# A change to a kernel

A Trainium2 kernel in raw Bass. Each change is traced through the code before it is run; then its result is given, and at the end why.

## The inputs

From the reference program:

~~~python
kernel_name = 'mk_vit_tower_d2_tok_img768_r4_566277'
~~~

The reference program's inputs, by name, type and shape:

~~~text
x: float32 [32, 3, 96, 96]
L0_tok_W: float32 [192, 768]
L0_tok_b: float32 [192]
L0_attn_W_q: float32 [192, 192]
L0_attn_W_k: float32 [192, 192]
L0_attn_W_v: float32 [192, 192]
L0_ffn_input_ids: int32 [1, 512]
L0_ffn_gate_w: float32 [192, 8]
L0_ffn_gate_bias: float32 [8]
L0_ffn_w1: float32 [8, 192, 768]
L0_ffn_w2: float32 [8, 768, 192]
L0_ffn_w3: float32 [8, 192, 768]
L0_ffn_w1s: float32 [192, 768]
L0_ffn_w2s: float32 [768, 192]
L0_ffn_w3s: float32 [192, 768]
L1_attn_Wq: float32 [192, 192]
L1_attn_Wk: float32 [192, 192]
L1_attn_Wv: float32 [192, 192]
L1_attn_Wu: float32 [192, 192]
L1_attn_Wg: float32 [36, 192]
L1_attn_Wo: float32 [192, 192]
L1_attn_prior_mu: float32 [1, 1, 12, 16]
L1_attn_prior_log_tau: float32 [1, 1, 12, 1]
L1_ffn_shared_gate: float32 [192, 384]
L1_ffn_shared_up: float32 [192, 384]
L1_ffn_shared_down: float32 [384, 192]
L1_ffn_routed_gate: float32 [3, 192, 384]
L1_ffn_routed_up: float32 [3, 192, 384]
L1_ffn_routed_down: float32 [3, 384, 192]
L1_ffn_router_w: float32 [192, 3]
L1_ffn_routing_bias: float32 [3]
~~~

## The kernel

This version passes the check below. Parts that the changes do not touch are left out, as marked.

~~~python
from contextlib import ExitStack
import concourse.bass as bass
from concourse import mybir
F32 = mybir.dt.float32
F32R = mybir.dt.float32r
I32 = mybir.dt.int32
ALU = mybir.AluOpType
ACT = mybir.ActivationFunctionType
AX = mybir.AxisListType
IMAGES, CHANNELS, SIDE, PATCH = 32, 3, 96, 16
SEQ = (SIDE // PATCH) ** 2
TOK = IMAGES * SEQ
D = 192
P = 128
TILES = TOK // P
CH = 3
CHW = TOK // CH
# ... lines 18 to 22 left out
BATCHES = [(0, 4), (4, 8), (8, GROUPS)]
# ... lines 24 to 29 left out
E0, F0 = 8, 768
E1, F1 = 3, 384
E1P = 4
PICKS = 2
WT = 256
# ... lines 35 to 39 left out
NWA = 3 * D + E0 + E1P
EPS = 1e-5
LN_TILES = (((0, 4), (4, 7), (7, 9)),) + (((0, 3), (3, 6), (6, 9)),) * 3
# ... lines 43 to 48 left out
SHARED_AT = ((4, 0), (4, 1), (5, 0), (5, 1), (6, 0), (6, 1), (4, 0), (4, 1), (5, 0))
SHARED_ADD = ((0, 2, 4), (2, 4, 5), (4, 6, 6), (6, 8, 4), (8, 9, 5))
TAIL = WORKS + 1
TAIL_AT = ((6, 0), (6, 1), (7, 0))
TAIL_ADD = ((6, 8, 6), (8, 9, 7))
AHEAD = 2
BACK = ((0, 2, 3), (2, 3, 4), (3, 5, 7), (5, 6, 1), (6, 8, 6), (8, 9, 3))
# ... lines 56 to 70 left out
R_GB = R_TOKB + D
R_RB = R_GB + E0
R_MU = R_RB + E1P
R_TAU = R_MU + D
NROWS = R_TAU + HEADS
# ... lines 76 to 82 left out
OUT_ORDER = [(k, n) for c in range(CH) for k, n in [("t", g) for g in range(*BATCHES[c])] +
             [("f", t) for t in range(3 * c, 3 * c + 3)]]
OUT_BANKS = [7] * 7 + [(6, 7)[i % 2] for i in range(7, 20)]
OUTPUT = [(k, n, OUT_BANKS[i], next((OUT_ORDER[j] for j in range(i - 1, -1, -1) if OUT_BANKS[j] == OUT_BANKS[i]),
                                    None)) for i, (k, n) in enumerate(OUT_ORDER)]
OUT_AT = {7: (0, 1, 2), 8: (3, 4, 5), 9: (6,)}
class Moe:
    def __init__(self, experts, width):
        self.works = experts + 1
        self.width = width
        self.fc = width // P
        self.cols = 4 * width + self.fc * D
        self.pieces = 4 + 2
MOE0, MOE1 = Moe(E0, F0), Moe(E1, F1)
# ... lines 97 to 107 left out
def tower(nc, patches, tokw, consts, rows, wa, l1w, wo, moe0w, moe0d, moe1w, xs, ys, out):
    xs = nc.dram_tensor("marked_rows", (SLOTS, XW1), F32, kind="Internal").ap()
    ys = ys.rearrange("w s d -> (w s) d")
    with ExitStack() as ctx:
# ... lines 112 to 115 left out
        bank = [ctx.enter_context(nc.psum_tensor(f"bank{i}", [P, 512], F32)) for i in range(8)]
# ... lines 117 to 123 left out
        row = sb("row", [P, NROWS])
# ... lines 125 to 141 left out
        comb1 = sb("comb1", [P, TILES, E1])
# ... lines 143 to 150 left out
        rt = [sb(f"rt{i}", [P, TILES * E0]) for i in range(6)]
# ... lines 152 to 167 left out
        with r1a:
# ... lines 169 to 192 left out
            with ExitStack() as s:
                A0 = dict(s=[sb(f"a0s{b}", [P, CHW], F32, s) for b in range(2)],
                          t=[sb(f"a0t{b}", [P, CHW], F32, s) for b in range(2)],
                          h=[sb(f"a0h{b}", [P, MOE0.fc, CHW], F32, s) for b in range(2)])
# ... lines 197 to 199 left out
        with r1b:
# ... lines 201 to 213 left out
            for b in range(2):
                W1.append(dict(
                    stage=sb(f"stage1{b}", [P, MOE1.cols], F32, r1b),
# ... lines 217 to 241 left out
        rt1_z, rt1_b, rt1_p = sem("rt1_z"), sem("rt1_b"), sem("rt1_p")
# ... lines 243 to 248 left out
        ld_g = [sem(f"ld_g{c}") for c in range(CH)]
# ... lines 250 to 259 left out
        (l1_mu, l1_cen, l1_csq, l1_var, l1_std, l1_hr, l1_on, l1_oT, l1_oTc, l1_f, l1_h) = (
# ... lines 261 to 266 left out
        def wcols2(a, b):
            return (slice(0, P), slice(a, b))
# ... lines 269 to 274 left out
        PBLK = [(2 * j, min(2 * j + 2, TILES)) for j in range(5)]
        @block.sync
        def _(sp):
            sp.dma_start(tokw_sb[:], tokw).then_inc(ld_tokw, 16)
            for j, (t0, t1) in enumerate(PBLK):
                a, b = t0 * P * PATCH_K, t1 * P * PATCH_K
                sp.dma_start(patch[:, a:b], patches[:, a:b]).then_inc(ld_patch[j], 16)
                if j == 0:
                    sp.dma_start(row[:], rows).then_inc(ld_row, 16)
# ... lines 284 to 337 left out
            for c in range(CH):
                for j in range(PICKS):
                    a = SPARE + j * TOK + c * CHW
                    sp.dma_start(G[:, 3 * c:3 * c + 3, j, :], ys[a:a + CHW, :].rearrange(
                        "(t p) d -> p t d", p=P)).then_inc(ld_g[c], 16)
            sp.wait_ge(ln_var, 3 * CH)
            for n in range(MOE1.works):
                if n >= 2:
                    sp.wait_ge(moe_sems[1]["w_lo"], MOE1.pieces * (n - 1))
                sp.dma_start(W1[n % 2]["stage"][:], moe1w[n]).then_inc(ld_stage1[n % 2], 16)
            last = (MOE1.works - 1) * TILES
            for c in range(CH):
                sp.wait_ge(moe_sems[1]["acc_done"], last + 3 * (c + 1))
                sp.dma_start(out.rearrange("(t p) d -> p t d", p=P)[:, 3 * c:3 * c + 3, :],
                             H[:, 3 * c:3 * c + 3, :]).then_inc(stored, 16)
            sp.wait_ge(stored, 16 * CH)
        def moe_pe(pe, m, W, A, S, n, odd, first, between={}):
            FC = m.fc
            def gate_up(c):
                if first:
                    pe.wait_ge(ln_lo, 20 + 2 * c)
                if c == 0:
                    pe.wait_ge(S["w_lo"], n * m.pieces + m.pieces)
                for fc in range(FC):
                    par = ((3 * odd + c) * FC + fc) % 2
                    if not (first and c == 0 and fc < 2):
                        pe.wait_ge(S["h_ready"], n * (3 * FC) + (c * FC + fc - 1))
                    for mat, bk in ((0, par), (1, 2 + par)):
                        w = W[odd]
                        ts = terms((w["h"][:], w["l"][:], w["t"][:]),
                                   (slice(0, P), mat, slice(fc * P, fc * P + P)), slice(c * CHW, c * CHW + CHW))
                        for i, (x, wt) in enumerate(ts):
                            last = nc.tensor.matmul(bank[bk][:, 0:CHW], wt, x, start=(i == 0), stop=(i == 4))
                    last.then_inc(S["gu_ready"], 1)
            def down(nn, o, c):
                q = (o * 3 + c) % 2
                pe.wait_ge(S["hl_ready"], nn * (3 * FC) + (c + 1) * FC)
                for t in range(3):
                    d = 9 * nn + 3 * c + t
                    if d >= 4:
# ... lines 378 to 385 stand in the diff
                    for fc in range(FC):
                        hh, hl = A["hh"][q][:, fc, cols], A["hl"][q][:, fc, cols]
                        for lhs, rhs in ((hh, w["dh"]), (hh, w["dl"]), (hl, w["dh"])):
                            last = nc.tensor.matmul(bank[4 + d % 4][:, 0:D], lhs, rhs[:, fc, :],
                                                    start=(k == 0), stop=(k == 3 * FC - 1))
                            k += 1
                    last.then_inc(S["down_ready"], 1)
            gate_up(0)
            if not first:
                down(n - 1, 1 - odd, 2)
            if 0 in between:
                between[0]()
            gate_up(1)
            if 1 in between:
                between[1]()
            down(n, odd, 0)
            gate_up(2)
            if 2 in between:
                between[2]()
            down(n, odd, 1)
            return down
        def split_hi_piece(m, W, odd, i):
            w, F = W[odd], m.width
            if i < 4:
                mat, two = i // 2, i % 2
                src = w["stage"][:, (2 * mat + two) * F:(2 * mat + two + 1) * F]
                return src, (w["t"] if two else w["h"])[:, mat, :]
            a, b = ((0, m.fc - 1), (m.fc - 1, m.fc))[i - 4]
            src = w["stage"][:, 4 * F + a * D:4 * F + b * D].rearrange("p (f d) -> p f d", d=D)
            return src, w["dh"][:, a:b, :]
        def split_lo_piece(m, W, odd, i):
            w, F = W[odd], m.width
            src, hi = split_hi_piece(m, W, odd, i)
            if i < 4:
                mat, two = i // 2, i % 2
                if two:
                    t = w["t"][64:P, mat, :]
                    return src[64:P], t, t
                return src, hi, w["l"][:, mat, :]
# ... lines 425 to 433 left out
        def moe_weights_pool(pool, m, W, S, n, odd, pieces=None):
# ... lines 435 to 440 left out
        def moe_act(act, m, W, A, S, L, n, odd, first, last, n_pairs, between={}):
            FC = m.fc
            for c in range(CH):
                for fc in range(FC):
# ... lines 445 to 449 left out
                    nc.scalar.activation(A["s"][par][:], bank[par][:, 0:CHW], ACT.Silu).then_inc(S["silu_ready"], 1)
# ... lines 451 to 483 left out
        def moe_dve(dve, m, A, S, n, odd, first, weight, before, between={}):
            FC = m.fc
            for c in range(CH):
                for fc in range(FC):
# ... lines 488 to 493 left out
                    nc.vector.tensor_tensor(A["hf"][par][:], bank[2 + par][:, 0:CHW], A["s"][par][:],
# ... lines 495 to 501 left out
                elif c > 0:
# ... lines 503 to 509 left out
        def e_operands(n, c, w, cols):
            ws = [w["h"][cols], w["l"][cols], w["h"][cols], w["t"][cols], w["t"][cols]]
            if c is not None:
                xc = slice(c * CHW, (c + 1) * CHW)
# ... lines 514 to 520 left out
        def e_silu(fc, width, routed):
            return bank[gate_bank(fc, True)][:, 0:width] if routed else A0["s"][fc % 2][:, 0:width]
        def e_gate_up(pe, u, n, par, c, these=range(MOE0.fc)):
            width = WT if c is None else CHW
# ... lines 525 to 528 left out
            for fc in these:
# ... lines 530 to 532 left out
                elif not (isinstance(n, int) and n == 1 and fc == 2):
# ... lines 534 to 536 left out
                for mat in range(2):
                    for i, (x, w) in enumerate(e_operands(par, c, W0[par], (slice(0, P), mat,
                                                                            slice(fc * P, fc * P + P)))):
                        b = 2 + fc % 2 if mat else gate_bank(fc, c is None)
                        last = nc.tensor.matmul(bank[b][:, 0:width], w, x, start=(i == 0), stop=(i == 4))
                last.then_inc(S0["gu_ready"], 1)
        def e_down(pe, u, qpar, n, par, shared, loaded, these=range(MOE0.fc)):
            pe.wait_ge(S0["h_ready"], u + these[-1] + 1)
            pe.wait_ge(ld_w2[par], loaded)
            for t in range(3 if shared else 2):
                if shared:
                    at, side = TAIL_AT[t] if n == TAIL else SHARED_AT[u // FC0 * 3 + t]
                    dst = bank[at][:, side * D:(side + 1) * D]
                    if u == 2 * FC0 and side == 0:
                        pe.wait_ge(S0["acc_done"], at - 3)
# ... lines 552 to 563 left out
        def e_rows(pe, n, at, loaded):
            pe.wait_ge(ld_x[at], loaded)
# ... lines 566 to 569 left out
            for half in range(2):
                for t in range(WT // P):
                    last = nc.tensor.transpose(bank[6][:, half * WT + t * P:half * WT + (t + 1) * P],
                                               XR[at][:, t, half * P:(half + 1) * P], ident)
# ... lines 574 to 583 left out
        def e_split_low(engine, eng, n, par, parts=range(4)):
# ... lines 585 to 597 left out
        def e_act(act, u, width, following, rows, between={}, these=range(MOE0.fc)):
            routed = width == WT
            for fc in these:
# ... lines 601 to 603 left out
                nc.scalar.activation(e_silu(fc, width, routed), bank[gate_bank(fc, routed)][:, 0:width],
# ... lines 605 to 616 left out
        def e_clip(dve, u, fc, width):
            dve.wait_ge(S0["gu_ready"], u + (fc + 1))
            if width == CHW and not (u == 0 and fc < 2):
                dve.wait_ge(S0["h_ready"], u + (fc - 1))
            nc.vector.tensor_scalar(A0["t"][fc % 2][:, 0:width], bank[2 + fc % 2][:, 0:width], LIMIT, -LIMIT,
                                    ALU.min, ALU.max).then_inc(S0["clip_ready"], 1)
        def e_product(dve, u, qpar, fc, width):
            dve.wait_ge(S0["silu_ready"], u + (fc + 1))
            dve.wait_ge(S0["clip_ready"], u + (fc + 1))
            nc.vector.scalar_tensor_tensor(out=A0["h"][qpar][:, fc, 0:width], in0=e_silu(fc, width, width == WT),
                                           scalar=SILU_LIMIT, in1=A0["t"][fc % 2][:, 0:width], op0=ALU.min,
                                           op1=ALU.mult).then_inc(S0["h_ready"], 1)
        def e_dve(dve, u, qpar, width, freed, rows, before, between={}, these=range(MOE0.fc)):
            if freed is not None:
                dve.wait_ge(S0["down_ready"], freed)
            for fc in these:
                e_clip(dve, u, fc, width)
                e_product(dve, u, qpar, fc, width)
# ... lines 635 to 645 left out
        def e_acc(dve, t0, t1, at, ready):
            dve.wait_ge(S0["down_ready"], ready)
            nc.vector.tensor_tensor(H[:, t0:t1, :], bank[at][:, 0:(t1 - t0) * D].rearrange("p (t d) -> p t d", d=D),
                                    H[:, t0:t1, :], ALU.add).then_inc(S0["acc_done"], 1)
# ... lines 650 to 656 left out
        def _(pe):
            def transposes(k, c):
# ... lines 659 to 661 left out
                t0, t1 = LN_TILES[k][c]
                for half in range(2):
                    for t in range(t0, t1):
# ... lines 665 to 667 left out
            def embed(j, tiles):
                t0, t1 = PBLK[j]
                if tiles[0] == t0:
                    pe.wait_ge(ld_patch[j], 16)
                n = (t1 - t0) * P
                pb = patch[:, t0 * P * PATCH_K:t1 * P * PATCH_K].rearrange("p (k n) -> p k n", n=n)
                for t in tiles:
# ... lines 675 to 678 left out
                if tiles[-1] == t1 - 1:
# ... lines 680 to 685 left out
            def project_qk(b, j):
                g0, g1 = BATCHES[b]
                n = (g1 - g0) * GW
                for i in range(4):
                    a, dst = i * HALF, ring(j + i)
                    for k, (x, w) in enumerate(terms(wa3, wcols2(a, a + HALF), slice(g0 * GW, g1 * GW))):
                        last = nc.tensor.matmul(dst[0:HALF, 0:n], w, x, start=(k == 0), stop=(k == 4))
                    last.then_inc(proj_done, 1)
            def project_v(b, j):
                for i, a in enumerate(range(*BATCHES[b], 2)):
                    dst = ring(j + i)
                    for g in range(a, min(a + 2, GROUPS)):
                        for k, (x, w) in enumerate(terms(wa3, wcols2(2 * D, 3 * D), slice(g * GW, (g + 1) * GW))):
                            last = nc.tensor.matmul(dst[0:GW, (g - a) * D:(g - a + 1) * D], x, w, start=(k == 0),
                                                    stop=(k == 4))
                    last.then_inc(proj_done, 1)
            def dots(b, projected):
                pe.wait_ge(proj_out, projected)
                g0, g1 = BATCHES[b]
                for g in range(g0, g1):
                    cols = slice(g * GW, (g + 1) * GW)
                    for half in range(2):
                        last = nc.tensor.matmul(bank[S_BANK[b]][0:GW, (g - g0) * GW:(g - g0 + 1) * GW],
                                                qT[:, half, cols], kT[:, half, cols], start=(half == 0),
                                                stop=(half == 1))
                last.then_inc(a0_s, 1)
            def turned(b):
                pe.wait_ge(a0_p, b + 1)
                g0, g1 = BATCHES[b]
                for g in range(g0, g1):
                    last = nc.tensor.transpose(bank[PT_BANK[b]][0:GW, (g - g0) * GW:(g - g0 + 1) * GW], Pm[:, g, :],
                                               ident[0:GW, 0:GW])
                last.then_inc(a0_pt, 1)
            def mixed(b, projected):
                pe.wait_ge(proj_out, projected)
                pe.wait_ge(a0_ptc, b + 1)
                g0, g1 = BATCHES[b]
                for half in range(2):
                    for g in range(g0, g1):
                        last = nc.tensor.matmul(bank[PV_BANK[b][half]][0:HALF, (g - g0) * GW:(g - g0 + 1) * GW],
                                                V[:, g, half * HALF:(half + 1) * HALF], PT[:, g, :],
                                                start=True, stop=True)
                    last.then_inc(a0_o, 1)
            def back(b):
                pe.wait_ge(a0_oc, 2 * b + 2)
                for t0, t1, at in BACK[2 * b:2 * b + 2]:
                    for t in range(t0, t1):
                        for half in range(2):
                            last = nc.tensor.transpose(
# ... lines 735 to 745 stand in the diff
            for j in range(3):
                embed(j, range(*PBLK[j]))
            embed(3, (6,))
            transposes(0, 0)
            embed(3, (7,))
            embed(4, (8,))
            pe.wait_ge(split_lo, 2)
            pe.wait_ge(pads, 4)
            pe.wait_ge(ln_lo, 2)
            project_qk(0, 0)
            transposes(0, 1)
            transposes(0, 2)
            dots(0, 4)
            project_v(0, 4)
            pe.wait_ge(ln_lo, 4)
            project_qk(1, 6)
            pe.wait_ge(ln_lo, 6)
            turned(0)
            dots(1, 10)
            mixed(0, 6)
            project_qk(2, 10)
            back(0)
            dots(2, 14)
            project_v(1, 14)
            turned(1)
            project_v(2, 16)
            mixed(1, 16)
            turned(2)
            transposes(1, 0)
            mixed(2, 18)
            back(1)
            back(2)
            pe.wait_ge(ln_lo, 8)
            e_gate_up(pe, 0, 0, 0, 0, range(1))
            pe.wait_ge(a0_add, 6)
            e_gate_up(pe, 0, 0, 0, 0, range(1, 2))
            router(3 * D, E0, range(0, 3), rt_z)
            transposes(1, 1)
            pe.wait_ge(ln_lo, 9)
            transposes(1, 2)
            pe.wait_ge(ln_lo, 10)
            router(3 * D, E0, range(3, 6), rt_z)
            pe.wait_ge(ln_lo, 12)
            router(3 * D, E0, range(6, 9), rt_z)
# ... lines 790 to 830 left out
            def chain(i):
# ... lines 832 to 848 left out
                elif kind == "et":
# ... lines 850 to 852 left out
                for g in range(g0, g1):
# ... lines 854 to 857 left out
                    elif kind == "et":
# ... lines 859 to 865 left out
            for g in range(GROUPS):
                if g == 2:
                    transposes(2, 1)
                elif g == 5:
                    pe.wait_ge(l1_out, 8)
                    transposes(2, 2)
                pe.wait_ge(ln_lo, 12 + 2 * -(-min((g + 1) * GW, TOK) // CHW) if g != 6 else 18)
                if g >= 3:
                    pe.wait_ge(l1_out, 2 * (g - 3) + 2)
                for half in range(2):
                    for i, (x, w) in enumerate(terms(l13, wcols2(half * L1H, (half + 1) * L1H),
                                                     slice(g * GW, (g + 1) * GW))):
# ... lines 878 to 917 left out
            def head_out(i):
                kind, n, b, used = OUTPUT[i]
                if i == 0:
                    pe.wait_ge(l1_read, len(CHAIN))
                if used is not None:
                    pe.wait_ge({"t": l1_oTc, "f": l1_h}[used[0]], used[1] + 1)
                if kind == "t":
                    pe.wait_ge(l1_on, BATCH_OF[n] + 1)
                    for half in range(2):
                        last = nc.tensor.transpose(bank[b][0:HALF, half * GW:(half + 1) * GW],
                                                   QK[:, n, 2 * D + half * HALF:2 * D + (half + 1) * HALF],
                                                   ident[0:GW, 0:GW])
                    last.then_inc(l1_oT, 1)
                else:
                    if n == 0:
                        pe.wait_ge(ld_wo, 16)
                    pe.wait_ge(l1_oTc, -(-(n + 1) * P // GW))
                    for half in range(2):
                        last = nc.tensor.matmul(bank[b][:, 0:D], OT[:, half, n * P:(n + 1) * P], wo_sb[:, half, :],
                                                start=(half == 0), stop=(half == 1))
                    last.then_inc(l1_f, 1)
            pe.wait_ge(l1_out, 2 * GROUPS)
            head_T(0)
            for g in range(GROUPS):
                outs = OUT_AT.get(g, ())
                if g + 1 < GROUPS:
                    head_T(g + 1)
                for i in outs[0:1]:
                    head_out(i)
                head_A(g)
                for i in outs[1:2]:
                    head_out(i)
                if g:
                    head_O(g - 1)
                for i in outs[2:3]:
                    head_out(i)
                for i in CHAIN_IN[g] if g < len(CHAIN_IN) else ():
                    chain(i)
            head_O(GROUPS - 1)
            transposes(3, 0)
            head_out(7)
# ... lines 959 to 975 stand in the diff
            def deviations(k, c):
                act.wait_ge(ln_var, 3 * k + c + 1)
                tc = slice(*LN_TILES[k][c])
                nc.scalar.activation(sd[:, tc], ve[:, tc], ACT.Sqrt).then_inc(ln_sd, 1)
            def high(k, c):
                act.wait_ge(ln_xt, 3 * k + c + 1)
                t0, t1 = LN_TILES[k][c]
                for x, b in zip((X01h, X2h), LN_BANKS[k][c]):
                    nc.scalar.activation(x[:, t0 * P:t1 * P], bank[b][:, 0:(t1 - t0) * P], ACT.Copy).then_inc(ln_hi, 1)
            def split_weights(s, wh, w2, n):
                act.wait_ge(ld_stage[s], 16)
                nc.scalar.activation(wh[:], W0[s]["stage"][:, 0:n], ACT.Copy).then_inc(split_hi, 1)
                nc.scalar.activation(w2[:], W0[s]["stage"][:, n:2 * n], ACT.Copy).then_inc(split_hi, 1)
            def projected_qk(b, i):
                g0, g1 = BATCHES[b]
                j = (0, 6, 10)[b] + i
                act.wait_ge(proj_done, j + 1)
                nc.scalar.activation((qT if i < 2 else kT)[:, i % 2, g0 * GW:g1 * GW],
                                     bank[RING[j % 3]][0:HALF, 0:(g1 - g0) * GW], ACT.Copy).then_inc(proj_out, 1)
            def projected_v(b, i):
                j = (4, 14, 16)[b] + i
                g = BATCHES[b][0] + 2 * i
                n = min(2, GROUPS - g)
                act.wait_ge(proj_done, j + 1)
                nc.scalar.activation(V[:, g:g + n, :], bank[RING[j % 3]][0:GW, 0:n * D].rearrange(
                    "p (g d) -> p g d", d=D), ACT.Copy).then_inc(proj_out, 1)
            def exponents(b):
                g0, g1 = BATCHES[b]
                act.wait_ge(a0_shift, b + 1)
                nc.scalar.activation(Pm[:, g0:g1, :], Pm[:, g0:g1, :], ACT.Exp,
                                     scale=float(D) ** -0.5).then_inc(a0_exp, 1)
            def turned_out(b):
                g0, g1 = BATCHES[b]
                act.wait_ge(a0_pt, b + 1)
                nc.scalar.activation(PT[:, g0:g1, :], bank[PT_BANK[b]][0:GW, 0:(g1 - g0) * GW].rearrange(
                    "p (g q) -> p g q", q=GW), ACT.Copy).then_inc(a0_ptc, 1)
            def mixed_out(b):
                g0, g1 = BATCHES[b]
# ... lines 1014 to 1058 left out
            def softplus():
                high(1, 2)
                for c in range(CH):
                    t0, t1 = LN_TILES[1][c]
                    act.wait_ge(ln_y, 3 + c + 1)
                    nc.scalar.activation(Y2[:, t0:t1, 0:D], Y[:, t0:t1, 0:D], ACT.Copy).then_inc(copied, 1)
                act.wait_ge(rt_neg, 1)
                nc.scalar.activation(rt[1][:], rt[1][:], ACT.Exp).then_inc(rt_e, 1)
                act.wait_ge(rt_u, 1)
                nc.scalar.activation(rt[3][:], rt[2][:], ACT.Ln).then_inc(rt_ln, 1)
                act.wait_ge(rt_sp, 1)
                nc.scalar.activation(rt[4][:], rt[3][:], ACT.Sqrt).then_inc(rt_sc, 1)
            e_act(act, 0, CHW, None, None, {1: softplus})
            e_act(act, FC0, CHW, None, None)
            for i in range(4):
                e_split_act(act, 1, 1, i, 32, None)
            e_act(act, 2 * FC0, CHW, None, None, these=range(AHEAD))
# ... lines 1076 to 1090 left out
            e_act(act, TAIL_U, CHW, None, None, these=range(AHEAD, FC0))
# ... lines 1092 to 1096 left out
            def exps(b):
# ... lines 1098 to 1101 left out
                cols = slice(g0 * GW, g1 * GW)
                nc.scalar.activation(sT[:, cols], sT[:, cols], ACT.Exp).then_inc(l1_ex, 1)
# ... lines 1104 to 1112 left out
            def head_copies(g):
                if g >= 2:
                    act.wait_ge(l1_A, 3 * (g - 1))
                elif g == 0:
# ... lines 1117 to 1120 left out
                for c in range(2):
                    ps = slice(64 * c, 64 * c + 64)
# ... lines 1123 to 1125 left out
                for c in range(2):
                    ps = slice(64 * c, 64 * c + 64)
# ... lines 1128 to 1166 left out
                project(g)
            exps(1)
            project(10)
            squares(1)
            roots(0)
            roots(1)
            head_copies(0)
            for g in range(GROUPS):
                outs = OUT_AT.get(g, ())
                if g in (6, 10):
                    head_deviations(g // 4 - 1)
                if g + 1 < GROUPS:
                    head_copies(g + 1)
                out_copies(outs[0:2])
                if g:
                    output_copy(g - 1)
                out_copies(outs[2:3])
                if g in (5, 9):
                    centred_squares(g // 4 - 1)
                if g == 3:
                    exps(2)
                j = g // 2 + 2
                if j < len(PAIRS):
                    (roots if g % 2 else squares)(j)
                if g == GROUPS - 1:
                    deviations(3, 0)
                for i in (g,) if g < GROUPS - 1 else (g, g + 1):
                    moe_weights_act(act, MOE1, W1, S1, ld_stage1, i // 6, i // 6, i % 6, None, 16)
            output_copy(GROUPS - 1)
            high(3, 0)
            out_copies(range(7, 14))
            centred_squares(2)
            deviations(3, 1)
            head_deviations(2)
            def turned_1():
                high(3, 1)
                out_copies(range(14, 20))
            def rooted_2():
                deviations(3, 2)
            def turned_2():
                high(3, 2)
            def sigmoids():
                act.wait_ge(rt1_b, 1)
                nc.scalar.activation(rt[4][:, 0:TILES * E1], rt[0][:, 0:TILES * E1], ACT.Sigmoid).then_inc(rt1_p, 1)
            for n in range(MOE1.works):
                moe_act(act, MOE1, W1, A1, S1, ld_stage1, n, n % 2, n == 0, n in (0, E1), 32,
                        {3: turned_1, 4: rooted_2, 6: turned_2, 9: sigmoids} if n == 0 else {})
            moe_high(act, MOE1, A1, S1, E1, E1 % 2, 3 * MOE1.fc - 1)
        @block.gpsimd
        def _(pool):
            nc.gpsimd.memset(zero[:, :, 0:D], 0.0).then_inc(zero_set, 1)
            pool.wait_ge(numbered, 2)
            pool.wait_ge(zero_set, 1)
            nc.gpsimd.tensor_copy(zero[:, :, D].bitcast(I32), spare[:]).then_inc(zero_set, 1)
            pool.wait_ge(zero_set, 2)
            for x in (X01h, X01l, X2h, X2l):
                nc.gpsimd.memset(x[:, TOK:XW].bitcast(F32), 0.0).then_inc(pads, 1)
            for s, (st, wh, wl, w2, n) in enumerate(((0, WAh, WAl, WA2, NWA), (1, L1h, L1l, L12, QKVG))):
                stage = W0[st]["stage"]
                pool.wait_ge(split_hi, 2 * s + 1)
                pool.wait_ge(*((split_lo, 2 * s) if s else (pads, 4)))
                nc.gpsimd.tensor_tensor(wl[:], stage[:, 0:n], wh[:].bitcast(F32), ALU.subtract).then_inc(split_lo, 1)
                pool.wait_ge(split_hi, 2 * s + 2)
                pool.wait_ge(split_lo, 2 * s + 1)
                nc.gpsimd.tensor_tensor(w2[64:P, :], stage[64:P, n:2 * n], w2[64:P, :].bitcast(F32),
                                        ALU.subtract).then_inc(split_lo, 1)
            pool.wait_ge(split_lo, 4)
            e_split_low(nc.gpsimd, pool, 0, 0)
            pool.wait_ge(zeroed, 16 * 4)
            pool.wait_ge(ln_xt, 6)
            pool.wait_ge(S0["w_lo"], 4)
            pool.wait_ge(copied, CH)
            for j, rows in enumerate((Y, Y2)):
                nc.gpsimd.tensor_scalar(rows[:, :, D].bitcast(I32), token[:], float(SPARE + j * TOK), None,
                                        ALU.add).then_inc(marked, 1)
                pool.wait_ge(marked, j + 1)
            pool.wait_ge(r_idx, 1)
            for t in range(TILES):
                for j, rows in enumerate((Y, Y2)):
                    nc.gpsimd.indirect_dma_start(
                        out=xs, out_offset=bass.IndirectOffsetOnAxis(ap=idx[:, j, t:t + 1], axis=0),
                        in_=rows[:, t, 0:XW1], in_offset=None).then_inc(scattered, 16)
            pool.wait_ge(scattered, 16 * PICKS * TILES)
            e_split_low(nc.gpsimd, pool, 2, 0)
            def send_home(n):
# ... lines 1252 to 1276 left out
            def rotate(j):
# ... lines 1278 to 1282 left out
                for i in range(2):
                    a, b = i * hh, (1 - i) * hh
                    table = const[0:GW, C_SIN + a:C_SIN + a + hh].unsqueeze(1).unsqueeze(1)
                    nc.gpsimd.tensor_tensor(B4[:, :, :, a:a + hh], src[:, :, :, b:b + hh],
                                            table.to_broadcast([GW, n, 2 * HEADS, hh]), ALU.mult).then_inc(l1_rb, 1)
# ... lines 1288 to 1291 left out
            def widen_keys(j):
# ... lines 1293 to 1297 left out
                for i in range(3):
                    f = CK[j % 2][:, i, 0:n, :] if i < 2 else rn[j % 2][:, 0:n, HEADS:2 * HEADS]
                    last = nc.gpsimd.tensor_tensor(
                        kw[j % 2][:, 0:n, :, i * HD:(i + 1) * HD],
                        QK[:, g0:g1, D:2 * D].rearrange("p g (h d) -> p g h d", d=HD),
                        f.unsqueeze(3).to_broadcast([GW, n, HEADS, HD]), ALU.mult)
                    last.then_inc(l1_kw if i == 2 else pool_step, 1)
            def head_norm(b, ready, factor, op, done):
# ... lines 1306 to 1308 left out
                nc.gpsimd.tensor_tensor(O, O, factor[:, g0:g1].unsqueeze(3).to_broadcast([GW, g1 - g0, HEADS, HD]),
# ... lines 1310 to 1341 left out
        def _(dve):
            own = Steps(dve, dve_step)
            def statistics(k, c):
                t0, t1 = LN_TILES[k][c]
                for t in range(t0, t1):
                    own.step(nc.vector.bn_stats(stat[:, t, :], H[:, t, :]))
                own.settle()
                for t in range(t0, t1):
                    own.step(nc.vector.bn_aggr(mv[:, t, :], stat[:, t, :]))
                own.settle()
                nc.vector.tensor_scalar(ve[:, t0:t1], mv[:, t0:t1, 1], EPS, None, ALU.add).then_inc(ln_var, 1)
            def normal(k, c):
                t0, t1 = LN_TILES[k][c]
                dve.wait_ge(ln_sd, 3 * k + c + 1)
                own.link(nc.vector.reciprocal(rstd[:, t0:t1], sd[:, t0:t1]))
                for t in range(t0, t1):
# ... lines 1358 to 1360 left out
                nc.vector.tensor_copy(Y[:, t0:t1, D:256], Y[:, t0:t1, P:D]).then_inc(ln_y, 1)
            def low(k, c):
                t0, t1 = LN_TILES[k][c]
                for i, (xl, xh) in enumerate(((X01l, X01h), (X2l, X2h))):
                    dve.wait_ge(ln_hi, 6 * k + 2 * c + i + 1)
                    nc.vector.tensor_tensor(xl[:, t0 * P:t1 * P], bank[LN_BANKS[k][c][i]][:, 0:(t1 - t0) * P],
                                            xh[:, t0 * P:t1 * P].bitcast(F32), ALU.subtract).then_inc(ln_lo, 1)
            def compare(keys, E):
                shape = [P, TILES, E, E]
                r = keys.rearrange("p (t e) -> p t e", e=E)
                other, mine = r.unsqueeze(2).to_broadcast(shape), r.unsqueeze(3).to_broadcast(shape)
# ... lines 1372 to 1376 left out
                own.link(nc.vector.tensor_tensor(k1, k1, low.unsqueeze(1).to_broadcast(shape), ALU.mult))
                own.link(nc.vector.tensor_tensor(k0, k0, k1, ALU.add))
                own.link(nc.vector.tensor_reduce(rt[5][:, 0:TILES * E].rearrange("p (t e) -> p t e", e=E), k0, AX.X,
                                                 ALU.add))
            def share(sc, E, comb_out, clip):
                rnk = rt[5][:, 0:TILES * E]
# ... lines 1383 to 1388 left out
                own.link(nc.vector.tensor_tensor(comb_out, rnk.rearrange("p (t e) -> p t e", e=E),
                                                 rsum[1][:].unsqueeze(2).to_broadcast([P, TILES, E]), ALU.mult))
            def pair(b, t0, t1):
                return bank[b][:, 0:(t1 - t0) * D].rearrange("p (t d) -> p t d", d=D)
# ... lines 1393 to 1401 left out
            bias = row[:, R_TOKB:R_TOKB + D].unsqueeze(1)
            nc.vector.tensor_scalar(tau[:], row[0:GW, R_TAU:R_TAU + HEADS], -50.0, 30.0, ALU.max,
                                    ALU.min).then_inc(l1_tau, 1)
            def prior():
                dve.wait_ge(l1_tau, 2)
                own.step(nc.vector.tensor_tensor(tmu[:].rearrange("p (h d) -> p h d", d=HD),
                                                 row[0:GW, R_MU:R_MU + D].rearrange("p (h d) -> p h d", d=HD),
                                                 tau[:].unsqueeze(2).to_broadcast([GW, HEADS, HD]), ALU.mult))
# ... lines 1410 to 1412 left out
            def embedded(j):
                t0, t1 = PBLK[j]
                dve.wait_ge(tok_done, j + 1)
                own.step(nc.vector.tensor_tensor(H[:, t0:t1, :], pair(j, t0, t1), bias.to_broadcast([P, t1 - t0, D]),
                                                 ALU.add))
            def shift(b):
# ... lines 1419 to 1422 left out
                own.link(nc.vector.tensor_tensor(
                    pm, bank[S_BANK[b]][0:GW, 0:n * GW].rearrange("p (g q) -> p g q", q=GW),
                    amask.unsqueeze(1).to_broadcast([GW, n, GW]), ALU.add))
                own.link(nc.vector.tensor_reduce(mx[:, g0:g1], pm, AX.X, ALU.max))
                nc.vector.tensor_tensor(pm, pm, mx[:, g0:g1].unsqueeze(2).to_broadcast([GW, n, GW]),
                                        ALU.subtract).then_inc(a0_shift, 1)
            def divide(b):
# ... lines 1430 to 1435 left out
                nc.vector.tensor_tensor(pm, pm, rr[:, g0:g1].unsqueeze(2).to_broadcast([GW, n, GW]),
                                        ALU.mult).then_inc(a0_p, 1)
            def attended(b):
                for i in range(2 * b, 2 * b + 2):
                    t0, t1, at = BACK[i]
                    dve.wait_ge(a0_back, i + 1)
                    nc.vector.tensor_tensor(H[:, t0:t1, :], pair(at, t0, t1), H[:, t0:t1, :],
# ... lines 1443 to 1479 left out
            z, e, u, l, sc = (rt[i][:] for i in range(5))
            def scores():
# ... lines 1482 to 1485 left out
                e_clip(dve, 0, 2, CHW)
# ... lines 1487 to 1497 left out
                e_clip(dve, 0, 3, CHW)
                dve.wait_ge(rt_sc, 1)
                own.link(nc.vector.tensor_tensor(
                    u.rearrange("p (t e) -> p t e", e=E0), sc.rearrange("p (t e) -> p t e", e=E0),
                    row[:, R_GB:R_GB + E0].unsqueeze(1).to_broadcast([P, TILES, E0]), ALU.add))
            def choose():
                nc.vector.tensor_scalar(sel[:], rt[5][:], 1.5, None, ALU.is_lt).then_inc(r_own, 1)
# ... lines 1505 to 1517 left out
            def bases():
# ... lines 1519 to 1521 left out
                own.link(nc.vector.tensor_tensor(
                    k0, count[:].unsqueeze(2).to_broadcast([P, E0, FULL]),
                    const[:, C_FULL:C_FULL + FULL].unsqueeze(1).to_broadcast([P, E0, FULL]), ALU.is_gt))
                own.link(nc.vector.tensor_reduce(works[:], k0, AX.X, ALU.add))
                k1 = rk[1][:, 0:E0 * E0].rearrange("p (e j) -> p e j", j=E0)
                own.link(nc.vector.tensor_tensor(k1, lower, works[:].unsqueeze(1).to_broadcast(ee), ALU.mult))
                own.link(nc.vector.tensor_reduce(base[:], k1, AX.X, ALU.add))
                own.link(nc.vector.tensor_scalar(count[:], base[:], float(WT), 1.0, ALU.mult, ALU.add))
            def slots():
                own.link(nc.vector.tensor_tensor(te(slot[:]), te(bank[7][:, 0:TILES * E0]),
                                                 count[:].unsqueeze(1).to_broadcast([P, TILES, E0]), ALU.add))
# ... lines 1533 to 1539 left out
            def experts():
                own.link(nc.vector.tensor_tensor(works[:], works[:], base[:], ALU.add))
                k0 = rk[0][:, 0:WORKS * E0].rearrange("p (k e) -> p k e", e=E0)
                own.link(nc.vector.tensor_tensor(
                    k0, const[:, C_WORK:C_WORK + WORKS].unsqueeze(2).to_broadcast([P, WORKS, E0]),
                    works[:].unsqueeze(1).to_broadcast([P, WORKS, E0]), ALU.is_ge))
                own.link(nc.vector.tensor_reduce(eidf[:], k0, AX.X, ALU.add))
                nc.vector.tensor_scalar(eid[:], eidf[:], 1.0, float(E0), ALU.add, ALU.min).then_inc(r_eid, 1)
            def weights():
                own.link(nc.vector.tensor_tensor(te(rt[0][:]), te(slot[:]), smx[:].unsqueeze(2).to_broadcast(
                    [P, TILES, E0]), ALU.is_equal))
                own.link(nc.vector.tensor_tensor(te(rt[0][:]), te(rt[0][:]), comb[:], ALU.mult))
                own.step(nc.vector.tensor_reduce(wpick[:, 0, :], te(rt[0][:]), AX.X, ALU.add))
                own.link(nc.vector.tensor_tensor(te(rt[1][:]), comb[:], te(rt[0][:]), ALU.subtract))
                own.link(nc.vector.tensor_reduce(wpick[:, 1, :], te(rt[1][:]), AX.X, ALU.add))
            for fc in range(2):
                e_clip(dve, 0, fc, CHW)
                e_product(dve, 0, 0, fc, CHW)
# ... lines 1558 to 1561 left out
            e_product(dve, 0, 0, 2, CHW)
            e_clip(dve, 0, 4, CHW)
            bases()
            slots()
            e_product(dve, 0, 0, 3, CHW)
            e_clip(dve, 0, 5, CHW)
            e_product(dve, 0, 0, 4, CHW)
            experts()
            e_product(dve, 0, 0, 5, CHW)
            e_dve(dve, FC0, 1, CHW, None, None, None)
# ... lines 1572 to 1575 left out
            for t0, t1, at in SHARED_ADD[0:3]:
                e_acc(dve, t0, t1, at, t1)
            e_dve(dve, 2 * FC0, 0, CHW, 3, None, None, these=range(AHEAD))
            e_rows_low(dve, 1, 1)
            for t0, t1, at in SHARED_ADD[3:5]:
                e_acc(dve, t0, t1, at, t1)
# ... lines 1582 to 1591 left out
            e_dve(dve, TAIL_U, 1, CHW, 2 * WORKS + 7, None, None, these=range(AHEAD, FC0))
# ... lines 1593 to 1604 left out
            for t0, t1, at in TAIL_ADD:
                e_acc(dve, t0, t1, at, TAIL_D + t1 - 6)
# ... lines 1607 to 1618 left out
            def chain(i):
# ... lines 1620 to 1624 left out
                if kind == "us":
                    w = W1b[:, g0:g1, :]
                    nc.vector.tensor_tensor(w, b[0:GW, 0:n * D].rearrange("p (g d) -> p g d", d=D),
                                            tmu[:].unsqueeze(1).to_broadcast([GW, n, D]),
# ... lines 1629 to 1632 left out
                    nc.vector.tensor_tensor(ES[:, g0:g1, HEADS:2 * HEADS], UB[:, g0:g1],
                                            tden[:].unsqueeze(1).to_broadcast([GW, n, HEADS]),
                                            ALU.mult).then_inc(l1_s, 1)
                elif kind == "st":
# ... lines 1637 to 1639 left out
                    nc.vector.tensor_tensor(
                        sT[:, g0 * GW:g1 * GW].rearrange("p (i s) -> p i s", s=SEQ), src,
                        m.unsqueeze(2).to_broadcast([HEADS, n * GI, SEQ]), ALU.subtract).then_inc(l1_read, 1)
                elif kind == "et":
# ... lines 1644 to 1662 left out
            def cosines(j):
# ... lines 1664 to 1666 left out
                table = const[0:GW, C_COS:C_COS + HD].unsqueeze(1).unsqueeze(1)
                nc.vector.tensor_tensor(gw(rotA[j % 2][:, 0:n, :]), gw(QK[:, g0:g1, 0:2 * D]),
                                        table.to_broadcast([GW, n, 2 * HEADS, HD]), ALU.mult).then_inc(l1_ra, 1)
# ... lines 1670 to 1674 left out
            def widen_queries(j):
# ... lines 1676 to 1696 left out
                for i in range(3):
                    ins = nc.vector.tensor_tensor(
                        qw[o][:, 0:n, :, i * HD:(i + 1) * HD], gw(QK[:, g0:g1, 0:D]),
                        CQ[o][:, i, 0:n, :].unsqueeze(3).to_broadcast([GW, n, HEADS, HD]), ALU.mult)
# ... lines 1701 to 1704 left out
            def masks(g):
                if g >= 2:
                    dve.wait_ge(l1_O, g - 1)
                for k in range(3):
                    dve.wait_ge(l1_A, 3 * g + k + 1)
                    nc.vector.tensor_tensor(
                        AT[g % 2][:, 4 * k:4 * k + 4, :], bank[3 + k][0:GW, 0:4 * GW].rearrange(
                            "p (h q) -> p h q", q=GW),
                        tri.unsqueeze(1).to_broadcast([GW, 4, GW]), ALU.mult).then_inc(l1_Am, 1)
# ... lines 1714 to 1728 left out
            def add_outputs(steps):
                for i in steps:
                    kind, t, b, _ = OUTPUT[i]
                    if kind == "f":
                        dve.wait_ge(l1_f, t + 1)
                        nc.vector.tensor_tensor(H[:, t, :], bank[b][:, 0:D], H[:, t, :], ALU.add).then_inc(l1_h, 1)
            for i in range(2):
                chain(i)
            cosines(0)
            for i in range(2, 7):
                chain(i)
            cosines(1)
            norms(0)
            for i in range(7, 10):
                chain(i)
            norms(1)
            widen_queries(0)
            for g in range(GROUPS):
                j = g // 2 + 2
                if g in (6, 10):
                    head_factors(g // 4 - 1)
                if g in (5, 9):
                    head_means(g // 4 - 1)
                if g % 2 == 0 and j - 1 < len(PAIRS):
                    widen_queries(j - 1)
                if j < len(PAIRS):
                    (norms if g % 2 else cosines)(j)
                masks(g)
                for i in CHAIN_IN[g] if g < len(CHAIN_IN) else ():
                    chain(i)
                add_outputs(OUT_AT.get(g, ()))
                if g == 9:
                    dve.wait_ge(l1_h, 3)
                    statistics(3, 0)
                if g in (5, 9):
                    head_variances(g // 4 - 1)
            normal(3, 0)
            head_means(2)
            low(3, 0)
            add_outputs(range(7, 14))
            dve.wait_ge(l1_h, 6)
            statistics(3, 1)
            head_variances(2)
            head_factors(2)
            normal(3, 1)
            def added_2():
                low(3, 1)
                add_outputs(range(14, 20))
                dve.wait_ge(l1_h, 9)
                statistics(3, 2)
            def normal_2():
                normal(3, 2)
            def low_2():
                low(3, 2)
            def router1():
                dve.wait_ge(rt1_z, 1)
                n1 = TILES * E1
# ... lines 1786 to 1792 stand in the diff
                share(rt[4][:, 0:n1], E1, comb1[:], False)
            def weight1(n):
                return (lambda tile: comb1[:, tile, n - 1:n]) if n else None
            for n in range(MOE1.works):
                moe_dve(dve, MOE1, A1, S1, n, n % 2, n == 0, weight1(n), weight1(n - 1) if n else None,
                        {3: added_2, 4: normal_2, 6: low_2, 9: router1} if n == 0 else {})
            moe_low(dve, MOE1, A1, S1, E1, E1 % 2, 3 * MOE1.fc - 1)
            moe_acc(dve, MOE1, S1, E1, 2, weight1(E1))
def moe_buffers(sb, scope, m, name):
    out = {}
    for key, shape, dt in (("s", [P, CHW], F32), ("hf", [P, CHW], F32),
                           ("hh", [P, m.fc, CHW], F32R), ("hl", [P, m.fc, CHW], F32R)):
        out[key] = [sb(f"{name}{key}{b}", shape, dt, scope) for b in range(2)]
    return out
def kernel(**inputs):
    import numpy as np
    import concourse.bacc as bacc
    from concourse.bass_utils import run_bass_kernel_spmd as run
    a = {k: np.asarray(v) for k, v in inputs.items()}
    def two(w):
        return np.concatenate([w[:P], np.concatenate([w[P:], w[P:]], axis=0)], axis=1)
    side = SIDE // PATCH
    x = a["x"].reshape(IMAGES, CHANNELS, side, PATCH, side, PATCH).transpose(0, 1, 2, 4, 3, 5)
    x = x.reshape(TOK, PATCH_K, P).transpose(2, 1, 0)
    x = np.concatenate([x[:, :, j:min(j + 2 * P, TOK)].reshape(P, -1) for j in range(0, TOK, 2 * P)], axis=1)
    tokw = a["L0_tok_W"].T.reshape(PATCH_K, P, D).transpose(1, 0, 2)
    consts = np.zeros((P, NCONST), np.float32)
    consts[:, C_ID:C_ID + P] = np.eye(P)
    i = np.arange(GW)
    same = (i[:, None] // SEQ) == (i[None, :] // SEQ)
    consts[:GW, C_MASK:C_MASK + GW] = np.where(same, 0.0, -1e30)
    consts[:GW, C_TRI:C_TRI + GW] = same & (i[:, None] <= i[None, :])
    inv = np.float32(1.0) / np.float32(10000.0) ** (np.arange(0, HD, 2, dtype=np.float32) / np.float32(HD))
    ang = (i % SEQ).astype(np.float32)[:, None] * inv[None, :]
    consts[:GW, C_COS:C_COS + HD] = np.repeat(np.cos(ang), 2, axis=1)
    consts[:GW, C_SIN:C_SIN + HD] = np.repeat(np.sin(ang), 2, axis=1) * np.where(np.arange(HD) < HD // 2, -1, 1)
    t = (i % SEQ + 1).astype(np.float32)
    consts[:GW, C_T], consts[:GW, C_RT], consts[:GW, C_NRT] = t, 1 / t, -1 / t
    e = np.arange(E0)
    consts[:, C_LOW:C_LOW + E0 * E0] = (e[None, :] < e[:, None]).astype(np.float32).reshape(1, -1)
# ... lines 1833 to 1851 left out
    moe1 += [expert(a["L1_ffn_routed_gate"][j], a["L1_ffn_routed_up"][j], a["L1_ffn_routed_down"][j], MOE1)
             for j in range(E1)]
# ... lines 1854 to 1864 left out
~~~

## The check

Each version is built for the chip and then run in the instruction-level simulator with its race detector on. The run must end, and the outputs must be finite and agree with the reference within bounds. A version can fail by a data race, a semaphore race, a deadlock, NaN or inf, wrong values, a read of memory that it has not written, or a refusal by the build. The simulator fills memory that was never written with NaN and refuses most reads of bytes that still belong to an earlier tile.

## Change 1, to the kernel above

~~~diff
--- before.py
+++ after.py
@@ -378,8 +378,6 @@
                         pe.wait_ge(S["acc_done"], d - 3)
                     elif d == 2:
                         pe.wait_ge(ln_lo, 24)
-                    elif d == 3:
-                        pe.wait_ge(rt1_b, 1)
                     w = W[o]
                     cols = slice(t * P, t * P + P)
                     k = 0
@@ -735,11 +733,11 @@
                                 bank[at][:, (t - t0) * D + half * HALF:(t - t0) * D + (half + 1) * HALF],
                                 oT[:, half, t * P:(t + 1) * P], ident[0:HALF, 0:HALF])
                     last.then_inc(a0_back, 1)
-            def router(col, width, tiles, z, at=6):
+            def router(col, width, tiles, z, at=6, column=0):
                 for t in tiles:
+                    cols = slice(column + t * width, column + (t + 1) * width)
                     for i, (x, w) in enumerate(terms(wa3, wcols2(col, col + width), slice(t * P, (t + 1) * P))):
-                        last = nc.tensor.matmul(bank[at][:, t * width:(t + 1) * width], x, w, start=(i == 0),
-                                                stop=(i == 4))
+                        last = nc.tensor.matmul(bank[at][:, cols], x, w, start=(i == 0), stop=(i == 4))
                 if tiles[-1] == TILES - 1:
                     last.then_inc(z, 1)
             pe.wait_ge(ld_tokw, 16)
@@ -959,17 +957,21 @@
             pe.wait_ge(l1_Oc, GROUPS)
             for i in range(8, 14):
                 head_out(i)
+            def router1(c):
+                router(3 * D + E0, E1P, range(3 * c, 3 * c + 3), rt1_z, 3, CHW)
             def turn_1():
+                router1(0)
                 transposes(3, 1)
                 for i in range(14, 20):
                     head_out(i)
             def turn_2():
+                router1(1)
                 transposes(3, 2)
-            def router1():
-                router(3 * D + E0, E1P, range(TILES), rt1_z, 7)
+            def router1_last():
+                router1(2)
             for n in range(MOE1.works):
                 down = moe_pe(pe, MOE1, W1, A1, S1, n, n % 2, n == 0,
-                              {0: turn_1, 1: turn_2, 2: router1} if n == 0 else {})
+                              {0: turn_1, 1: turn_2, 2: router1_last} if n == 0 else {})
             down(E1, E1 % 2, 2)
         @block.scalar
         def _(act):
@@ -1786,7 +1788,7 @@
                 z3 = rt[0][:, 0:n1]
                 nc.vector.tensor_tensor(
                     z3.rearrange("p (t e) -> p t e", e=E1),
-                    bank[7][:, 0:TILES * E1P].rearrange("p (t e) -> p t e", e=E1P)[:, :, 0:E1],
+                    bank[3][:, CHW:CHW + TILES * E1P].rearrange("p (t e) -> p t e", e=E1P)[:, :, 0:E1],
                     row[:, R_RB:R_RB + E1].unsqueeze(1).to_broadcast([P, TILES, E1]), ALU.add).then_inc(rt1_b, 1)
                 dve.wait_ge(rt1_p, 1)
                 compare(rt[4][:, 0:n1], E1)
~~~

### Trace

1. Hunks in order.
 - moe_pe.down: the `d == 3` wait on `rt1_b` is removed; it stood before the first write of bank 7.
 - router: gains `column`; the destination becomes `bank[at][:, column + t*width : ...]`.
 - PE router1: split into `router1(c)` with three tiles each, moved from bank 7 to bank 3 at column CHW. It is called at the head of turn_1, at the head of turn_2 and in between[2].
 - DVE router1: reads `bank[3][:, CHW:CHW + TILES * E1P]` in place of bank 7.

2. Sizes. TOK = 32·36 = 1152, TILES = 9, CHW = 384, E1P = 4. The new columns are 384 to 419. The bank holds 512 fp32, so they fit. With `column=0`, the older calls `router(3 * D, E0, range(0, 3), rt_z)` address what they addressed before. The call `router(3 * D + E0, E1P, range(3 * c, 3 * c + 3), rt1_z, 3, CHW)` passes at=3 and column=384 in the right positions. `router1` on the PE takes c, and `router1_last` takes none, matching `between[2]()`.

3. Does rt1_z still mean that all nine tiles are in? The increment is under `tiles[-1] == TILES - 1`, true only for c = 2 (tiles 6, 7, 8). It rides on the last matmul. The TensorE page of the Trainium skill states that matmuls complete in program order, so tiles 0 to 5 have landed by then. One increment meets `dve.wait_ge(rt1_z, 1)`.

4. Are the router's inputs ready? router1(0) follows gate_up(0), which waits `ln_lo, 20`. router1(1) follows gate_up(1) with 22, and router1(2) follows gate_up(2) with 24. `low` gives two increments per chunk, and 6·3 + 2·(c+1) is 20, 22, 24. Tiles 3c to 3c+2 match LN_TILES[3]. Inputs are ordered.

5. Is the removed wait still needed for bank 7? Tile d = 3 writes `bank[4 + d % 4]`, which is bank 7. The router has left that bank. Its last output use is OUTPUT step 19, read by DVE in `add_outputs(range(14, 20))`, which precedes `low(3, 2)`, the source of ln_lo 24. gate_up(2) waits for 24 before down(0, 0, 1) reaches d = 3. Bank 7 is covered. But that wait was also the only printed PE wait on `rt1_b`.

6. Do the sums survive shared use of bank 3? Up projections use `bank[bk][:, 0:CHW]` with bk = 2 + par, columns 0 to 383. Each group of five matmuls finishes before another begins on PE, so a `start` clears bits of no open group; it clears bits, not data. Columns 384 to 419 therefore keep their data through later gate_ups. Values would be right if no accesses clash.

7. Earlier contents of those columns: `masks` reads `bank[3 + k][0:GW, 0:4 * GW]`, with GW = 108 by the layout of three images of 36, so 0 to 431, overlapping the new range. On DVE, masks precede `low(3, 0)`, whose ln_lo 20 PE has waited for. That old read is ordered.

8. Now the live users of bank 3 at router1(0). FC = 384/128 = 3. For n = 0, odd = 0, c = 0, par is 0, 1, 0: index 1 writes banks 1 and 3. Index 2 waits `S["h_ready"], n * (3 * FC) + (c * FC + fc - 1)` = 1. The increment of h_ready is not printed, but the reuse distance shows that count 1 stands for product 0. Product 1 is the DVE line `nc.vector.tensor_tensor(A["hf"][par][:], bank[2 + par][:, 0:CHW], A["s"][par][:],` with par = 1, reading bank 3. It needs Silu 1 and nothing on PE after index 1.

9. Question: does anything hold router1(0) until product 1 is done? turn_1 begins with `router1(0)`, and router contains no wait. The last PE wait is h_ready 1. So PE writes bank 3 columns 384 to 395 on all partitions while DVE may be reading bank 3 columns 0 to 383. The bytes are disjoint, but the bank and quadrants are shared. The PSUM page states that a TensorE write and a VectorE read in one bank and quadrant collide even at disjoint columns. In time, index 2's ten matmuls may hide this; no semaphore does.

10. The middle trip is tighter. c = 1 gives indices 3, 4, 5 with par 1, 0, 1. Index 5 is the last group before turn_2 and fills bank 3. Its wait was h_ready 4. router1(1) follows at once with 15 matmuls into bank 3, while Silu 5 and product 5 run after gu_ready. Nothing orders product 5's read against those writes.

11. Last trip: c = 2, indices 6, 7, 8, par 0, 1, 0. Index 8 waits h_ready 7, which is products 0 to 6. Product 7, reading bank 3, can still run during router1(2). Same shape as step 8.

12. Next, DVE's router read. It comes at between key 9 of moe_dve n = 0; the placing line is left out, but the key lies beyond the nine products 0 to 8. PE runs down(0, 0, 1) and then n = 1 gate_up(0): odd = 1, so par = (9 + 0) % 2 = 1 and the first group writes banks 1 and 3. Its waits are w_lo 12 and h_ready 9 + (0 − 1) = 8, meaning products 0 to 7. Neither is tied by a printed line to `.then_inc(rt1_b, 1)`. down(0, 0, 1) waits hl_ready 6 and, for d = 4 and 5, acc_done 1 and 2, all about earlier items. So the write of bank 3 and DVE's read of columns 384 to 419 are unordered too. The removed d = 3 wait would have put rt1_b before this write.

13. Legality: PE writes fp32 PSUM, and DVE reads one PSUM input with `row` in SBUF. The slice `[:, :, 0:E1]` drops the pad column. No space changes. Cycles: PE lost a wait and gained none, so no new deadlock appears.

14. Weighing. Values, counts and readiness hold, and the bytes themselves never overlap. Four places share bank 3 between PE and DVE without an order: steps 9, 10 and 11 for writes under the product reads, and step 12 for the read under the next expert's gate_up. The first met is router1(0) against product 1; the likeliest to coincide in time is router1(1) against product 5. The forecast is a PSUM bank conflict reported as a data race. The remaining doubt is whether the detector counts disjoint columns of one bank.

Verdict before the run: it fails with a data race (chance of passing: 29 in 100).

### Result

The version failed with a data race.

~~~text
PsumBankConflict: PSUM bank conflict (core 0): PE WRITE(bank3) and the earlier DVE READ(bank3) both use PSUM bank 3, partitions 0-31, and nothing orders them: the earlier instruction is DVE instruction #753 and engine PE is only synchronized with DVE instructions through #752.
Prior Instruction I-6857 : DVE TensorTensor wait:S[moe1_silu_ready]>=2 out=[dt.float32@a1hf1_set:[[384, 128], [1, 384]]] in=[dt.float32@bank3_set:[[512, 128], [1, 384]], dt.float32@a1s1_set:[[384, 128], [1, 384]]] op=AluOpType.mult  update:S[moe1_h_ready]++1
Current Instruction I-3208 :  PE Matmult out=[dt.float32@bank3_set+384:[[512, 128], [1, 4]]] in=[dt.float32r@WAh_set+584:[[588, 128], [1, 4]], dt.float32r@X_set:[[4752, 128], [1, 128]]] start_tensor_calc=True stop_tensor_calc=False tile_size=(128, 128) tile_position=(0, 0) 
~~~

## Trying a fix

Step 9 found this: I-3208 is `router1(0)` writing bank 3 from column 384, and I-6857 (DVE #753, silu_ready 2) is product 1, whose h_ready increment nothing awaits. Steps 10, 11 and 12 name the three other unordered pairs, mended too.

~~~diff
--- before.py
+++ after.py
@@ -359,4 +359,6 @@
                 if c == 0:
                     pe.wait_ge(S["w_lo"], n * m.pieces + m.pieces)
+                    if n == 1:
+                        pe.wait_ge(rt1_b, 1)
                 for fc in range(FC):
                     par = ((3 * odd + c) * FC + fc) % 2
@@ -959,4 +961,5 @@
                 head_out(i)
             def router1(c):
+                pe.wait_ge(S1["h_ready"], (2, 6, 8)[c])
                 router(3 * D + E0, E1P, range(3 * c, 3 * c + 3), rt1_z, 3, CHW)
             def turn_1():
~~~

Counts 2, 6 and 8 cover products 1, 5 and 7, the last DVE reads of bank 3 before each router part; rt1_b 1 covers the router read before expert 1 refills the bank. The new risk is a deadlock: product 5 must precede `low_2` at key 6, and the router read must not need expert 1. Both are likely, though the lines that place the keys are left out. A pass is expected. Chance of passing: 90 in 100.

The patched version passed the check.

The pass confirms that the four waits end the reported conflict and build no deadlock; no hunk ran alone, and the patched version was not run on a chip. The patch cures the fault, giving up the overlap of router parts with products 1, 5 and 7. "whose h_ready increment nothing awaits" is too wide: index 3 awaits count 2, after `router1(0)`. The forecast guessed where the keys fall, as those lines are left out.

## Why change 1 failed

By the PSUM page of the Trainium skill a TensorE write and a VectorE read in one bank and quadrant collide even at disjoint columns: wrong data and status 1004 if they overlap in time. Whether they overlap on a chip is not run. Before the change the router sat in bank 7, and the next printed write of bank 3 was index 3, which waits `h_ready` 2; the banks of `transposes(3, 1)` are left out.

The trace in hindsight. The forecast was right. Step 9 decided it, and the message's increment of `moe1_h_ready` also bears out step 8's inferred count. Step 1 says the wait stood before "the first write of bank 7"; it stood before `down`'s first, since `OUT_BANKS` puts fourteen earlier outputs there. Step 7's GW = 108 and step 12's placing of `acc_done` rest on left-out lines. The result settles step 14's doubt: disjoint columns of one bank do count. Steps 10, 11 and 12 were not reported, as the run shows only the first conflict; the patched version orders each of them with a wait and keeps the router in bank 3.

To carry over. When matmul outputs move into spare columns of a PSUM bank that another engine also uses, check that a wait covers that engine's latest access to the bank in the same quadrants, not only to the new columns, and that the next matmul write there after the last of these outputs waits for the read of the new columns.
